# A change to a kernel

A Trainium2 kernel in raw Bass. Each change is traced through the code before it is run; then its result is given, and at the end why.

## The inputs

From the reference program:

~~~python
kernel_name = 'mk_flamingo_gated_d1_seqx_r8_055a3b'
~~~

The reference program's inputs, by name, type and shape:

~~~text
x: float32 [4, 256, 256]
ctx_2048: float32 [4, 256, 256]
g_xattn: float32 [1]
g_ffn: float32 [1]
L0_xattn_ln_w: float32 [256]
L0_xattn_ln_b: float32 [256]
L0_xattn_wq: float32 [2048, 256]
L0_xattn_wq_scale: float32 []
L0_xattn_q_in_scale: float32 [256]
L0_xattn_wqx: float32 [2048, 256]
L0_xattn_wqx_scale: float32 []
L0_xattn_qx_in_scale: float32 [256]
L0_xattn_wk: float32 [1024, 256]
L0_xattn_wk_scale: float32 []
L0_xattn_k_in_scale: float32 [256]
L0_xattn_wv: float32 [1024, 256]
L0_xattn_wv_scale: float32 []
L0_xattn_v_in_scale: float32 [256]
L0_xattn_w_kv_x: float32 [2048, 256]
L0_xattn_qln_w: float32 [128]
L0_xattn_qln_b: float32 [128]
L0_xattn_kln_w: float32 [128]
L0_xattn_kln_b: float32 [128]
L0_xattn_qxln_w: float32 [128]
L0_xattn_qxln_b: float32 [128]
L0_xattn_kxln_w: float32 [128]
L0_xattn_kxln_b: float32 [128]
L0_xattn_wproj: float32 [256, 4096]
L0_xattn_proj_w_scale: float32 []
L0_xattn_proj_in_scale: float32 []
L0_xattn_proj_smooth: float32 [4096]
L0_ffn_w_gate: float32 [256, 8]
L0_ffn_w1: float32 [8, 256, 512]
L0_ffn_w3: float32 [8, 256, 512]
L0_ffn_w2: float32 [8, 512, 256]
~~~

## The kernel

This version passes the check below. Parts that the changes do not touch are left out, as marked.

~~~python
from contextlib import ExitStack
import concourse.bass as bass
from concourse import mybir
P = 128
F32, F32R = mybir.dt.float32, mybir.dt.float32r
BF16, F16, I16 = mybir.dt.bfloat16, mybir.dt.float16, mybir.dt.int16
ALU = mybir.AluOpType
ACT = mybir.ActivationFunctionType
AX = mybir.AxisListType.X
EPS = 1e-5
FP8_MAX = 448.0
GRID = 2.0 ** -8
CLIP = FP8_MAX * GRID
ROUND7 = 1.5 * 2.0 ** 23 * 2.0 ** 7
WHOLE = 1.5 * 2.0 ** 23
C_LNW, C_LNB, C_INS, C_HLN, C_SMOOTH, C_SCAL = 0, 2, 4, 12, 20, 52
N_COLS = 60
S_WQ, S_WQX, S_WK, S_WV, S_PROJ, S_PIN, S_GX, S_GF = range(8)
def attention(nc, x, ctxT, wT, wkvT, wpT, cols, eye, acc, attn_gate, ident, col, half, spare, row_norm):
    B, S, H = x.shape
    T = B * S
    NT = T // P
    KT = H // P
    ST = S // P
    D = P
    G = 8
    BLK = 8 * D
    NC_C = 6
    HC = 2 * S
    es = ExitStack()
    with es:
        def sb(name, shape, dt=F32):
            return es.enter_context(nc.sbuf_tensor(name, shape, dt))
        def sem(name):
            return es.enter_context(nc.semaphore(name))
        def bank(name):
            return es.enter_context(nc.psum_tensor(name, [P, 512], F32))
        inv_in = sb("inv_in", [P, 8])
        inv_smooth = sb("inv_smooth", [P, 32])
# ... lines 40 to 53 stand in the diff
        w_raw = spare[:].rearrange("p (k c) -> p k c", k=KT)
        x1 = spare[:].rearrange("p (t h) -> p t h", t=NT)
        x1_stat6 = sb("x1_stat6", [P, NT, 6])
        x1_mv = sb("x1_mv", [P, NT, 2])
        x1_rstd = sb("x1_rstd", [P, NT])
        w_sum = sb("w_sum", [P, KT, NC_C])
        w_scale = sb("w_scale", [P, KT, 8])
        w_mean = sb("w_mean", [P, KT, NC_C])
        w_ring = sb("w_ring", [P, 2, 2, KT, BLK], F32R)
# ... lines 63 to 72 stand in the diff
        v_lo = sb("v_lo", [P, B, ST, 2 * D], F32R)
# ... lines 74 to 80 stand in the diff
        y16 = sb("y16", [P, 2, 2 * S], F16)
        cq = sb("cq", [P, 2, 2, 2 * S], F32R)
        gate = sb("gate", [P, 4])
        pj_a, pj_b = bank("pj_a"), bank("pj_b")
# ... lines 85 to 95 stand in the diff
        wp_hi_done, wp_ready = sem("wp_hi_done"), sem("wp_ready")
        pj_done, stats_ready, var_eps, rstd_ready, normq_done, normkv_done = (
            sem("pj_done"), sem("stats_ready"), sem("var_eps"), sem("rstd_ready"),
            sem("normq_done"), sem("normkv_done"))
        tq_done, aff_done, qhi_done, khi_done, ksplit_done, qsplit_done, xsplit_done = (
            sem("tq_done"), sem("aff_done"), sem("qhi_done"), sem("khi_done"), sem("ksplit_done"),
            sem("qsplit_done"), sem("xsplit_done"))
        scores_done, max_done, exp_done, rsum_ready, probs_ready = (
            sem("scores_done"), sem("max_done"), sem("exp_done"), sem("rsum_ready"), sem("probs_ready"))
# ... lines 105 to 120 stand in the diff
            return not isinstance(unit, int) or unit < U
        def later(g, par, b, by):
            n = b + by
            return (g + n // B, (par + n // B) % 2, n % B)
        block = es.enter_context(nc.Block())
        def steps(eng, step):
            for g in range(G):
                for b in range(B):
                    step(g, g % 2, b)
        @block.sync
        def _(sp):
# ... lines 132 to 134 left out
            def load_w(g):
                for blk, src, at, n in ((0, wq_v, g * 2 * D, 2), (2, wq_v, g * 2 * D + 2 * G * D, 2),
                                        (4, wq_v, g * D + 4 * G * D, 1), (7, wq_v, g * D + 5 * G * D, 1),
                                        (5, wkv_v, g * D, 1), (6, wkv_v, g * D + G * D, 1)):
                    sp.dma_start(w_raw[:, :, blk * D:(blk + n) * D],
                                 src[:, :, bass.ds(at, n * D)]).then_inc(w_loaded, 16)
            def load_wp(g):
# ... lines 142 to 152 stand in the diff
                sp.sem_inc(sync_gate, 1)
                load_w(g)
                sp.wait_ge(wp_ready, g)
                sp.sem_inc(sync_gate, 1)
                load_wp(g)
            sp.wait_ge(w_ready, G)
            sp.dma_start(x1, x.rearrange("b (s p) h -> p (b s) h", p=P)).then_inc(x_reloaded, 16)
        @block.tensor
        def _(pe):
            def project_q(v, par, b, st, to=pj_a, free=None):
                n = 2 * v + st if free is None else free
                t0 = (b * ST + st) * P
                if above(n, 0):
                    pe.wait_ge(normq_done, n)
                for typ, c0 in ((0, 0), (1, 2 * D)):
                    for i, (k, part) in enumerate(((0, 0), (0, 1), (1, 0), (1, 1))):
                        m = pe.matmul(to[:, c0:c0 + 2 * D], xq[:, typ, k, t0:t0 + P],
                                      w_ring[:, par, part, k, c0:c0 + 2 * D], start=i == 0, stop=i == 3)
                m.then_inc(pj_done, 1)
            def project_kv(v, par, b, st, to=pj_b, free=None):
                n = 2 * v + st if free is None else free
                t0 = (b * ST + st) * P
                if above(n, 0):
                    pe.wait_ge(normkv_done, n)
                for typ, c0, o0 in ((2, 4 * D, 0), (3, 7 * D, 3 * D)):
                    for i, (k, part) in enumerate(((0, 0), (0, 1), (1, 0), (1, 1))):
                        pe.matmul(to[:, o0:o0 + D], xq[:, typ, k, t0:t0 + P],
                                  w_ring[:, par, part, k, c0:c0 + D], start=i == 0, stop=i == 3)
                trio = [(k, c, part) for k in range(KT) for c, part in ((ctx_hi, 0), (ctx_hi, 1), (ctx_lo, 0))]
                for i, (k, c, part) in enumerate(trio):
                    m = pe.matmul(to[:, D:3 * D], c[:, k, t0:t0 + P], w_ring[:, par, part, k, 5 * D:7 * D],
                                  start=i == 0, stop=i == len(trio) - 1)
                m.then_inc(pj_done, 1)
# ... lines 186 to 201 left out
            def turn_probs(u, a, st):
                f = 4 * u + 2 * a + st
                pe.wait_ge(probs_ready, f + 1)
                if above(f, 0):
                    pe.wait_ge(ptlo_done, f)
                for kt in range(ST):
                    for h in range(2):
# ... lines 209 to 223 stand in the diff
                if above(2 * u + a, 0):
                    pe.wait_ge(o_read, 2 * u + a)
                vc = (1 - a) * D
                trio = [(kt, l, r) for kt in range(ST) for l, r in ((v_hi, pt_hi), (v_lo, pt_hi), (v_hi, pt_lo))]
                for i, (kt, l, r) in enumerate(trio):
                    m = pe.matmul(o_bank[:], l[:, b, kt, vc:vc + D],
# ... lines 230 to 232 left out
            def out_project(g, par, b, u, st):
                if st == 0:
# ... lines 235 to 237 left out
                    if above(u, 0):
                        pe.wait_ge(acc_read, u)
                n = 0
                for a in range(2):
                    for h in range(2):
                        for part in range(2):
                            m = pe.matmul(acc_bank[:, st * H:(st + 1) * H],
                                          cq[:, b % 2, a, h * S + st * P:h * S + (st + 1) * P],
                                          wp_ring[:, par, part, 2 * a + h, :], start=n == 0, stop=n == 7)
# ... lines 247 to 272 stand in the diff
                bh = later(g, par, b, 1)[2]
                g1, p1, b1 = later(g, par, b, -1)
                g2, p2, b2 = later(g, par, b, -2)
                if above(u, 0):
                    turn_probs(u - 1, 1, 0)
                scores(u, b, 0, 0)
# ... lines 279 to 284 stand in the diff
                    project_q(u + 2, pv, bv, 0)
                if above(u, 0):
                    turn_probs(u - 1, 1, 1)
                if below(u + 2):
                    project_kv(u + 2, pv, bv, 0)
                if above(u, 1):
# ... lines 291 to 315 left out
        def _(act):
            def square_q(v, st, src=pj_a):
                act.wait_ge(pj_done, 2 * (2 * v + st) + 1)
# ... lines 319 to 321 left out
            def square_kv(v, b, st, src=pj_b):
                act.wait_ge(pj_done, 2 * (2 * v + st) + 2)
# ... lines 324 to 326 left out
                if st == 0 and above(v, B - 1):
                    act.wait_ge(pv_done, 2 * v - 2 * B + 2)
                act.copy(v_hi[:, b, st, :], src[:, 2 * D:4 * D]).then_inc(stats_ready, 1)
            def exps(u, a, st):
                f = 4 * u + 2 * a + st
                act.wait_ge(max_done, f + 1)
                if above(f, 1):
                    act.wait_ge(pt_done, f - 1)
                for h in range(2):
                    e = act.activation(probs[:, st, h * S:(h + 1) * S], s_bank[st][:, h * S:(h + 1) * S], ACT.Exp,
                                       bias=nmax[:, st, h:h + 1], accum_out=psumm[:, st, h:h + 1])
                e.then_inc(exp_done, 1)
            def probs_hi(u, a, st):
# ... lines 340 to 350 stand in the diff
                n = 2 * u + a
                act.wait_ge(pv_done, n + 1)
                if not isinstance(n, int):
                    act.sem_inc(act_gate, 1)
                if above(n, 1):
                    act.wait_ge(clip_done, n - 1)
                    if not isinstance(n, int):
                        act.sem_inc(act_gate, 1)
                for h in range(2):
                    m = act.activation(y_bf[:, a, h * S:(h + 1) * S], o_bank[:, h * S:(h + 1) * S], ACT.Copy,
# ... lines 361 to 388 stand in the diff
                    act.wait_ge(stats_ready, n)
                if n >= 2:
# ... lines 391 to 409 stand in the diff
                    c = 2 * b + place if g > 0 else (b - 1) * 9 + 2 * place
                    for n in ((c,) if g > 0 else (c, c + 1)):
                        if 0 <= n < 4:
                            weights_hi(g + 1, (g + 1) % 2, n)
            def step(g, par, b):
                u = 4 * g + b
                bv = (b + 2) % B
# ... lines 417 to 448 left out
        def _(dve):
            def head_bc(r, n):
                return r.rearrange("p (n o) -> p n o", o=1).broadcast_to([P, n, D])
            def normalise_q(v, b, st, src=pj_a):
                dve.wait_ge(rstd_ready, 2 * v + st + 1)
                dve.tensor_tensor(qn[:, b % 2, st, 0:4 * D].rearrange("p (n d) -> p n d", d=D),
                                  src[:].rearrange("p (n d) -> p n d", d=D), head_bc(rstd[:, st, 0:4], 4),
                                  ALU.mult).then_inc(normq_done, 1)
            def normalise_kv(v, b, st, src=pj_b):
                dve.wait_ge(rstd_ready, 2 * v + st + 1)
                dve.tensor_tensor(qn[:, b % 2, st, 4 * D:6 * D].rearrange("p (n d) -> p n d", d=D),
                                  src[:, 0:2 * D].rearrange("p (n d) -> p n d", d=D),
                                  head_bc(rstd[:, st, 4:6], 2), ALU.mult)
                dve.tensor_tensor(v_lo[:, b, st, :], src[:, 2 * D:4 * D], v_hi[:, b, st, :].bitcast(F32),
                                  ALU.subtract).then_inc(normkv_done, 1)
            def split_heads(u, b, i):
                c = slice(*((0, HC), (2 * HC, 3 * HC), (HC, 2 * HC))[i])
                if i == 1:
                    dve.wait_ge(aff_done, 3 * u + 2)
                    dve.tensor_copy(qk_hi[:, b % 2, c], qk[:, c]).then_inc(khi_done, 1)
                    dve.wait_ge(khi_done, u + 1)
                else:
                    dve.wait_ge(qhi_done, 2 * u + 1 + i // 2)
                dve.tensor_tensor(qk_lo[:, b % 2, c], qk[:, c], qk_hi[:, b % 2, c].bitcast(F32),
                                  ALU.subtract).then_inc((qsplit_done, ksplit_done, xsplit_done)[i], 1)
# ... lines 474 to 477 left out
            def row_sum(u, a, st):
                dve.wait_ge(exp_done, 4 * u + 2 * a + st + 1)
                dve.reciprocal(rsum[:, st, :], psumm[:, st, :]).then_inc(rsum_ready, 1)
            def probs_lo(u, a, st):
                dve.wait_ge(pthi_done, 4 * u + 2 * a + st + 1)
                c = slice(st * P, (st + 1) * P)
                dve.tensor_tensor(pt_lo[:, :, c], pt_bank[:].rearrange("p (n s) -> p n s", n=4),
                                  pt_hi[:, :, c].bitcast(F32), ALU.subtract).then_inc(ptlo_done, 1)
            def quantise(u, a):
                n = 2 * u + a
                if above(n, 1):
                    dve.wait_ge(cq_done, n - 1)
                dve.wait_ge(o_read, n + 1)
                dve.tensor_scalar(y16[:, a, :], y_bf[:, a, :], -CLIP, CLIP, ALU.max, ALU.min).then_inc(clip_done, 1)
                dve.wait_ge(clip_done, n + 1)
                dve.tensor_scalar(y16[:, a, :].bitcast(I16), y16[:, a, :].bitcast(I16), ROUND7, -ROUND7,
                                  ALU.add, ALU.add).then_inc(grid_done, 1)
# ... lines 495 to 501 stand in the diff
                dve.wait_ge(gated, 3)
                dve.wait_ge(acc_read, U - B + b + 1)
                for t in tiles:
                    dve.scalar_tensor_tensor(x1[:, t, :], acc[:, t, :], attn_gate[:, 0:1], x1[:, t, :],
                                             ALU.mult, ALU.add).then_inc(x1_ready, 1)
                for t in tiles:
                    dve.wait_ge(x1_ready, t + 1)
                    dve.bn_stats(x1_stat6[:, t, :], x1[:, t, :]).then_inc(x1_stats, 1)
                for t in tiles:
                    dve.wait_ge(x1_stats, t + 1)
                    dve.bn_aggr(x1_mv[:, t, :], x1_stat6[:, t, :]).then_inc(x1_mean, 1)
            def x1_normalise(b):
                dve.wait_ge(x1_rstd_ready, b + 1)
                for t in range(b * ST, (b + 1) * ST):
                    dve.tensor_scalar(acc[:, t, :], x1[:, t, :], x1_mv[:, t, 0:1], x1_rstd[:, t:t + 1],
                                      ALU.subtract, ALU.mult).then_inc(row_norm, 1)
            def sum_weights(g, k):
# ... lines 519 to 532 stand in the diff
                    m.then_inc(w_centred, 1)
            def weights_lo(g, par, c):
                dve.wait_ge(w_hi_done, 4 * g + c + 1)
                k, c0 = c // 2, (c % 2) * BLK // 2
                m = dve.tensor_tensor(w_ring[:, par, 1, k, c0:c0 + BLK // 2], w_raw[:, k, c0:c0 + BLK // 2],
# ... lines 538 to 617 stand in the diff
                if b == 2 and g + 2 < G and place > 0:
                    sum_weights(g + 2, place)
                if b == 3 and g + 2 < G:
                    centre_weights(g + 2, 0, ((0, 1, 2, 3), (4, 5, 7))[place])
                if b == 0 and g > 0 and g + 1 < G:
                    centre_weights(g + 1, 1, ((0, 1, 2, 3), (4, 5, 7))[place])
# ... lines 624 to 693 left out
        def _(pool):
# ... lines 695 to 698 left out
            def power(v, st):
                n = 2 * v + st
                wait(stats_ready, n + 1)
                pool.tensor_scalar(rstd[:, st, 0:6], ssq[:, st, 0:6], EPS, 1.0, ALU.add, ALU.mult).then_inc(var_eps, 1)
                wait(var_eps, n + 1)
                pool.tensor_tensor(rstd[:, st, 0:6], rstd[:, st, 0:6], half[:, 0:6], ALU.pow).then_inc(rstd_ready, 1)
# ... lines 705 to 711 left out
            def heads_hi(u, b, i):
                wait(aff_done, 3 * u + i + 1)
                c = slice(i // 2 * HC, (i // 2 + 1) * HC)
                pool.tensor_scalar(qk_hi[:, b % 2, c], qk[:, c], 1.0, 1.0, ALU.mult, ALU.mult).then_inc(qhi_done, 1)
            def widen(u, b, a):
                wait(grid_done, 2 * u + a + 1)
                if above(u, 1):
                    wait(out_done, u - 1)
                pool.tensor_scalar(cq[:, b % 2, a, :], y16[:, a, :], 1.0 / GRID, 1.0, ALU.mult, ALU.mult)\
                    .then_inc(cq_done, 1)
            def x1_power(b):
                pool.wait_ge(x1_mean, (b + 1) * ST)
                r = x1_rstd[:, b * ST:(b + 1) * ST]
                pool.tensor_scalar(r, x1_mv[:, b * ST:(b + 1) * ST, 1], EPS, 1.0, ALU.add, ALU.mult).then_inc(x1_eps, 1)
                pool.wait_ge(x1_eps, b + 1)
                pool.tensor_tensor(r, r, half[:, 0:ST], ALU.pow).then_inc(x1_rstd_ready, 1)
            def wp_hi(g, par, a):
                if a == 0:
                    wait(wp_loaded, 32 * (g + 1))
                    if above(g, 1):
                        wait(out_done, 4 * (g - 1))
                n = slice(2 * a, 2 * a + 2)
                pool.tensor_scalar(wp_ring[:, par, 0, n], wp_raw[:, n], 1.0, 1.0, ALU.mult, ALU.mult).then_inc(wp_hi_done, 1)
            def wp_lo(g, par, a):
                wait(wp_hi_done, 2 * g + a + 1)
                n = slice(2 * a, 2 * a + 2)
                m = pool.tensor_tensor(wp_ring[:, par, 1, n], wp_raw[:, n], wp_ring[:, par, 0, n].bitcast(F32),
# ... lines 739 to 772 stand in the diff
                b1, bh = (b - 1) % B, (b + 1) % B
                prep = below(4 * g + 4)
                if above(u, 0):
# ... lines 776 to 781 stand in the diff
                if isinstance(u, int) and u == U - 1:
                    x1_power(0)
                if below(u + 1):
                    heads_hi(u + 1, bh, 0)
# ... lines 786 to 789 left out
                if above(u, 0):
                    widen(u - 1, b1, 1)
# ... lines 792 to 797 stand in the diff
            steps(pool, step)
            scale_probs(U - 1, 1, 1)
            widen(U - 1, B - 1, 0)
            x1_power(B - 3)
            x1_power(B - 2)
            widen(U - 1, B - 1, 1)
            x1_power(B - 1)
def experts(nc, w_gate, w1, w3, w2, tables, out, acc, attn_gate, ident, col, half, spare, row_norm, x_hat, row_sum, SLOTS):
    NT, H = acc.shape[1:]
    E, _, I = w1.shape
    KT, IT = H // P, I // P
    TOP = 2
    CAP = 30.0
    es = ExitStack()
    with es:
        def sb(name, shape, dt=F32):
            return es.enter_context(nc.sbuf_tensor(name, shape, dt))
        def sem(name):
            return es.enter_context(nc.semaphore(name))
# ... lines 817 to 835 left out
        before = sb("before", [P, P], BF16)
# ... lines 837 to 898 left out
        def _(sp):
# ... lines 900 to 921 left out
        def _(pe):
# ... lines 923 to 957 left out
            for i in range(KT * NT // 4):
                k, t0 = i % KT, 4 * (i // KT)
# ... lines 960 to 1014 left out
        def _(act):
# ... lines 1016 to 1018 left out
            for i in range(KT * NT // 4):
                k, t0 = i % KT, 4 * (i // KT)
# ... lines 1021 to 1023 left out
            act.activation(cap[:], y_bank[0][:, 0:NT * E].rearrange("p (t e) -> p t e", e=E), ACT.Tanh,
                           scale=1.0 / CAP).then_inc(capped, 1)
# ... lines 1026 to 1047 left out
        def _(dve):
# ... lines 1049 to 1142 left out
        def _(pool):
# ... lines 1144 to 1167 left out
def block_kernel(nc, x, ctxT, wT, wkvT, wpT, cols, eye, w_gate, w1, w3, w2, tables, out):
    B, S, H = x.shape
    slots = slot_count(B * S, w1.shape[0])
    x_hat = nc.dram_tensor("x_hat", [B * S + P, H], F32).ap()
    row_sum = nc.dram_tensor("row_sum", [B * S + P, H], F32).ap()
    with (
        nc.sbuf_tensor("acc", [P, B * S // P, H], F32) as acc,
        nc.sbuf_tensor("attn_gate", [P, 1], F32) as attn_gate,
        nc.sbuf_tensor("ident", [P, P], F32) as ident,
        nc.sbuf_tensor("col", [P, N_COLS], F32) as col,
        nc.sbuf_tensor("half", [P, 8], F32) as half,
        nc.sbuf_tensor("spare", [P, B * S // P * H], F32) as spare,
# ... lines 1180 to 1183 left out
def table_columns(experts, slots, rows):
    at, firsts = 0, []
# ... lines 1186 to 1232 left out
~~~

## The check

Each version is built for the chip and then run in the instruction-level simulator with its race detector on. The run must end, and the outputs must be finite and agree with the reference within bounds. A version can fail by a data race, a semaphore race, a deadlock, NaN or inf, wrong values, a read of memory that it has not written, or a refusal by the build. The simulator fills memory that was never written with NaN and refuses most reads of bytes that still belong to an earlier tile.

## Change 1, to the kernel above

~~~diff
--- before.py
+++ after.py
@@ -40,14 +40,11 @@
         head_w = sb("head_w", [P, 8])
         stat6 = sb("stat6", [P, NT, 6])
         mv = sb("mv", [P, NT, 2])
-        lnr = sb("lnr", [P, 5, NT])
+        lnr = sb("lnr", [P, NT])
+        in_scale = sb("in_scale", [P, 8])
+        in_shift = sb("in_shift", [P, 8])
         QN = 2 * ST * NC_C * D
-        TH = T // 2
-        start = sb("start", [P, QN // 2 + KT * TH + 3 * TH // 2 + NC_C * D // 2])
-        ctx_raw = start[:, 0:KT * T].rearrange("p (k t) -> p k t", k=KT)
-        lnT = [start[:, i * QN // 2:i * QN // 2 + KT * TH].rearrange("p (k t) -> p k t", k=KT) for i in range(2)]
-        ybf_in, *y16_in = [start[:, QN // 2 + KT * TH + i * TH // 2:QN // 2 + KT * TH + (i + 1) * TH // 2]
-                           .bitcast((BF16, F16, F16)[i]) for i in range(3)]
+        start = sb("start", [P, QN + NC_C * D // 2])
         xq = sb("xq", [P, 4, KT, T], F32R)
         ctx_hi = sb("ctx_hi", [P, KT, T], F32R)
         ctx_lo = sb("ctx_lo", [P, KT, T], F32R)
@@ -63,10 +60,12 @@
         wp_raw = sb("wp_raw", [P, 4, H])
         wp_ring = sb("wp_ring", [P, 2, 2, 4, H], F32R)
         qn = start[:, 0:QN].rearrange("p (u s c) -> p u s c", u=2, s=ST)
-        sq_junk = start[:, QN // 2 + KT * TH + 3 * TH // 2:].bitcast(BF16).rearrange("p (n d) -> p n d", d=D)
+        sq_junk = start[:, QN:].bitcast(BF16).rearrange("p (n d) -> p n d", d=D)
         ssq = sb("ssq", [P, ST, 8])
         rstd = sb("rstd", [P, ST, 8])
-        qk = sb("qk", [P, 3 * HC])
+        shared = sb("shared", [P, 2 * 2 * S + 3 * HC])
+        qk = shared[:, 2 * 2 * S:]
+        ctx_raw = shared[:, 0:KT * T].rearrange("p (k t) -> p k t", k=KT)
         qk_hi = sb("qk_hi", [P, 2, 3 * HC], F32R)
         qk_lo = sb("qk_lo", [P, 2, 3 * HC], F32R)
         v_hi = sb("v_hi", [P, B, ST, 2 * D], F32R)
@@ -74,7 +73,7 @@
         nmax = sb("nmax", [P, 2, 2])
         psumm = sb("psumm", [P, 2, 2])
         rsum = sb("rsum", [P, 2, 2])
-        probs = sb("probs", [P, 2, 2 * S])
+        probs = shared[:, 0:2 * 2 * S].rearrange("p (s t) -> p s t", s=2)
         pt_hi = sb("pt_hi", [P, ST * 2, S], F32R)
         pt_lo = sb("pt_lo", [P, ST * 2, S], F32R)
         y_bf = sb("y_bf", [P, 2, 2 * S], BF16)
@@ -85,11 +84,14 @@
         s_bank = [bank("s_0"), bank("s_1")]
         t_bank = [bank("t_0"), bank("t_1")]
         o_bank, acc_bank = bank("o_bank"), bank("acc_bank")
-        cols_loaded, x_loaded, ctx_loaded = sem("cols_loaded"), sem("x_loaded"), sem("ctx_loaded")
+        cols_loaded = sem("cols_loaded")
+        x_loaded = [sem(f"x_loaded_{c}") for c in range(3)]
+        ctx_loaded = [sem(f"ctx_loaded_{c}") for c in range(3)]
         w_loaded, wp_loaded = sem("w_loaded"), sem("wp_loaded")
         consts_ready, ln_stats, ln_chain, ln_rstd = sem("consts_ready"), sem("ln_stats"), sem("ln_chain"), sem("ln_rstd")
-        z_ready, zt_done, ln_ready = sem("z_ready"), sem("zt_done"), sem("ln_ready")
+        z_ready, zt_done = sem("z_ready"), sem("zt_done")
         xq_y, xq_clip, xq_grid, xq_ready = sem("xq_y"), sem("xq_clip"), sem("xq_grid"), sem("xq_ready")
+        first_centred = sem("first_centred")
         ctx_hi_done, ctx_split = sem("ctx_hi_done"), sem("ctx_split")
         w_summed, w_centred = sem("w_summed"), sem("w_centred")
         w_hi_done, w_ready = sem("w_hi_done"), sem("w_ready")
@@ -105,16 +107,29 @@
         pt_done, pthi_done, ptlo_done = sem("pt_done"), sem("pthi_done"), sem("ptlo_done")
         pv_done, o_read, clip_done, grid_done, cq_done = (
             sem("pv_done"), sem("o_read"), sem("clip_done"), sem("grid_done"), sem("cq_done"))
-        out_done, acc_read, acc_zero = sem("out_done"), sem("acc_read"), sem("acc_zero")
+        out_done, acc_read = sem("out_done"), sem("acc_read")
         gated, x_reloaded, x1_ready = sem("gated"), sem("x_reloaded"), sem("x1_ready")
         x1_stats, x1_mean, x1_eps, x1_rstd_ready = sem("x1_stats"), sem("x1_mean"), sem("x1_eps"), sem("x1_rstd_ready")
         act_gate, w_meaned, w_scales_ready = sem("act_gate"), sem("w_meaned"), sem("w_scales_ready")
-        ones_set = sem("ones_set")
+        ones_set, inverted = sem("ones_set"), sem("inverted")
         pool_gate, sync_gate, var_eps0 = sem("pool_gate"), sem("sync_gate"), sem("var_eps0")
         W_DMAS = 6
         U = B * G
         pt_bank, hd_bank = t_bank
         early_banks = ((pj_a, pj_b), s_bank, (o_bank, acc_bank), (pj_a, pj_b))
+        chunks = ((0, 2), (2, 4), (4, 8))
+        y_bf_all = y_bf[:].rearrange("p a s -> p (a s)")
+        y16_all = y16[:].rearrange("p a s -> p (a s)")
+        def input_tile(n):
+            c = min(n // 8, 2)
+            i, w, slots = n - 8 * c, (chunks[c][1] - chunks[c][0]) * P, 4 if c < 2 else 2
+            typ, k, slot = i // KT, i % KT, i % slots
+            src = t_bank[c][:, k * w:(k + 1) * w] if c < 2 else t_bank[k][:]
+            slot = slice(slot * w, (slot + 1) * w)
+            to = xq[:, typ, k, chunks[c][0] * P:chunks[c][1] * P]
+            return c, typ * KT + k, src, y_bf_all[:, slot], y16_all[:, slot], to
+        def slot_users(n):
+            return n - 3 if n < 16 else (14, 16)[n - 16] if n < 18 else n - 1
         def above(value, least):
             return not isinstance(value, int) or value > least
         def below(unit):
@@ -142,11 +157,21 @@
                 for a in range(2):
                     sp.dma_start(wp_raw[:, 2 * a:2 * a + 2, :],
                                  wp_v[:, bass.ds(g * 2 + a * 2 * G, 2), :]).then_inc(wp_loaded, 16)
-            sp.dma_start(acc[:], x.rearrange("b (s p) h -> p (b s) h", p=P)).then_inc(x_loaded, 16)
+            def load_x(c):
+                t = slice(*chunks[c])
+                sp.dma_start(acc[:, t], x.rearrange("b (s p) h -> p (b s) h", p=P)[:, t]).then_inc(x_loaded[c], 16)
+            def load_ctx(c):
+                t = slice(chunks[c][0] * P, chunks[c][1] * P)
+                sp.dma_start(ctx_raw[:, :, t], ctxT.rearrange("(k p) t -> p k t", p=P)[:, :, t]).then_inc(ctx_loaded[c], 16)
+            load_x(0)
             sp.dma_start(col[:], cols).then_inc(cols_loaded, 16)
             sp.dma_start(ident[:], eye).then_inc(cols_loaded, 16)
-            sp.dma_start(ctx_raw, ctxT.rearrange("(k p) t -> p k t", p=P)).then_inc(ctx_loaded, 16)
+            load_x(1)
             load_w(0)
+            load_ctx(0)
+            load_ctx(1)
+            load_x(2)
+            load_ctx(2)
             load_wp(0)
             with sp.Fori(1, G) as g:
                 sp.wait_ge(w_ready, g)
@@ -209,15 +234,15 @@
                         c = (kt * 2 + h) * P
                         m = pe.transpose(pt_bank[:, c:c + P], probs[:, st, h * S + kt * P:h * S + (kt + 1) * P], ident[:])
                 m.then_inc(pt_done, 1)
-            def turn_heads(u, b, i):
+            def turn_heads(u, b, i, to=hd_bank):
                 if i < 2:
                     pe.wait_ge((normq_done, normkv_done)[i], 2 * u + 2)
-                if above(3 * u + i, 0):
+                if u > 0:
                     pe.wait_ge(aff_done, 3 * u + i)
                 for j, blk in enumerate(((0, 1), (4, 5), (2, 3))[i]):
                     for st in range(ST):
                         c = (j * ST + st) * P
-                        m = pe.transpose(hd_bank[:, c:c + P], qn[:, b % 2, st, blk * D:(blk + 1) * D], ident[:])
+                        m = pe.transpose(to[:, c:c + P], qn[:, b % 2, st, blk * D:(blk + 1) * D], ident[:])
                 m.then_inc(tq_done, 1)
             def values(u, b, a):
                 pe.wait_ge(ptlo_done, 4 * u + 2 * a + 2)
@@ -247,26 +272,36 @@
                             n += 1
                 if st == ST - 1:
                     m.then_inc(out_done, 1)
+            def turn_input(c):
+                pe.wait_ge(z_ready, c + 1)
+                if c == 2:
+                    pe.wait_ge(xq_y, 16)
+                for k in range(KT):
+                    for j, t in enumerate(range(*chunks[c])):
+                        to = t_bank[c][:, (k * 2 + j) * P:(k * 2 + j + 1) * P] if c < 2 else t_bank[k][:, j * P:(j + 1) * P]
+                        m = pe.transpose(to, acc[:, t, k * P:(k + 1) * P], ident[:])
+                m.then_inc(zt_done, 1)
             pe.wait_ge(cols_loaded, 32)
-            for i in range(KT * NT // 4):
-                k, t0 = i % KT, 4 * (i // KT)
-                pe.wait_ge(z_ready, t0 + 4)
-                if i >= 2:
-                    pe.wait_ge(ln_ready, i - 1)
-                for j in range(4):
-                    m = pe.transpose(t_bank[i % 2][:, j * P:(j + 1) * P], acc[:, t0 + j, k * P:(k + 1) * P], ident[:])
-                m.then_inc(zt_done, 1)
-            pe.wait_ge(xq_ready, 4 * KT)
-            pe.wait_ge(ctx_split, 1)
+            turn_input(0)
+            turn_input(1)
+            pe.wait_ge(xq_ready, 8)
             pe.wait_ge(w_ready, 1)
-            for n in range(3):
-                project_q(n // ST, 0, n // ST, n % ST, *early_banks[n][:1], 0)
-                project_kv(n // ST, 0, n // ST, n % ST, *early_banks[n][1:], 0)
+            for n in range(2):
+                project_q(0, 0, 0, n, early_banks[n][0], 0)
+                if n == 0:
+                    pe.wait_ge(ctx_split, 1)
+                project_kv(0, 0, 0, n, early_banks[n][1], 0)
+            turn_input(2)
+            pe.wait_ge(xq_ready, 16)
+            pe.wait_ge(ctx_split, 2)
+            project_q(1, 0, 1, 0, o_bank, 0)
+            project_kv(1, 0, 1, 0, acc_bank, 0)
             project_q(1, 0, 1, 1, pj_a, 1)
             project_kv(1, 0, 1, 1, pj_b, 1)
-            for i in range(3):
-                turn_heads(0, 0, i)
-            pe.wait_ge(xq_ready, 8 * KT)
+            turn_heads(0, 0, 0, s_bank[0])
+            turn_heads(0, 0, 1, s_bank[1])
+            pe.wait_ge(xq_y, 24)
+            turn_heads(0, 0, 2)
             def step(g, par, b):
                 u = 4 * g + b
                 gv, pv, bv = later(g, par, b, 2)
@@ -279,6 +314,9 @@
                 scores(u, b, 0, 1)
                 if below(u + 1):
                     turn_heads(u + 1, bh, 0)
+                if u == 0:
+                    pe.wait_ge(xq_ready, 24)
+                    pe.wait_ge(ctx_split, 3)
                 if below(u + 2):
                     if bv == 0:
                         pe.wait_ge(w_ready, gv + 1)
@@ -340,11 +378,11 @@
                 act.wait_ge(pt_done, 4 * u + 2 * a + st + 1)
                 act.copy(pt_hi[:, :, st * P:(st + 1) * P],
                          pt_bank[:].rearrange("p (n s) -> p n s", n=4)).then_inc(pthi_done, 1)
-            def affine(u, i):
+            def affine(u, i, src=hd_bank):
                 act.wait_ge(tq_done, 3 * u + i + 1)
                 at = (0, 2 * HC, HC)[i]
                 for w, c0, n in (((0, 0, HC),), ((2, 0, S), (3, S, S)), ((1, 0, HC),))[i]:
-                    m = act.activation(qk[:, at + c0:at + c0 + n], hd_bank[:, c0:c0 + n], ACT.Identity,
+                    m = act.activation(qk[:, at + c0:at + c0 + n], src[:, c0:c0 + n], ACT.Identity,
                                        scale=head_w[:, 2 * w:2 * w + 1], bias=head_w[:, 2 * w + 1:2 * w + 2])
                 m.then_inc(aff_done, 1)
             def smooth(g, u, a):
@@ -361,28 +399,27 @@
                                        scale=inv_smooth[:, bass.ds(g * 2 + a * 16 + h, 1)])
                 m.then_inc(o_read, 1)
             def weights_hi(g, par, c):
-                act.wait_ge(w_centred, 2 * g + 1 + c // 2)
-                if c == 0:
-                    if above(g, 1):
-                        act.wait_ge(pj_done, 16 * (g - 1))
+                if g == 0:
+                    act.wait_ge((w_centred, first_centred)[c // 2], 1)
+                else:
+                    act.wait_ge(w_centred, 2 * g + c // 2)
+                if c == 0 and g > 1:
+                    act.wait_ge(pj_done, 16 * (g - 1))
                 k, c0 = c // 2, (c % 2) * BLK // 2
                 act.copy(w_ring[:, par, 0, k, c0:c0 + BLK // 2], w_raw[:, k, c0:c0 + BLK // 2]).then_inc(w_hi_done, 1)
             act.wait_ge(cols_loaded, 32)
             act.activation(gate[:, 0:1], col[:, C_SCAL + S_GX:C_SCAL + S_GX + 1], ACT.Tanh).then_inc(gated, 1)
-            act.wait_ge(ctx_loaded, 16)
-            act.copy(ctx_hi[:], ctx_raw).then_inc(ctx_hi_done, 1)
-            act.wait_ge(ctx_split, 1)
-            for i in range(KT * NT // 4):
-                half_i, k = i // KT, i % KT
-                act.wait_ge(zt_done, i + 1)
-                act.activation(lnT[half_i][:, k, :], t_bank[i % 2][:], ACT.Identity,
-                               scale=col[:, C_LNW + k:C_LNW + k + 1],
-                               bias=col[:, C_LNB + k:C_LNB + k + 1]).then_inc(ln_ready, 1)
-            def widen_in(n):
-                half_i, typ, k = n // (4 * KT), n // KT % 4, n % KT
-                act.wait_ge(xq_grid, n + 1)
-                act.activation(xq[:, typ, k, half_i * TH:(half_i + 1) * TH], y16_in[n % 2], ACT.Copy,
-                               scale=1.0 / GRID).then_inc(xq_ready, 1)
+            def affine_in(n):
+                c, col_i, src, to, _, _ = input_tile(n)
+                act.wait_ge(zt_done, c + 1)
+                if n >= 4:
+                    act.wait_ge(xq_clip, slot_users(n))
+                act.activation(to, src, ACT.Identity, scale=in_scale[:, col_i:col_i + 1],
+                               bias=in_shift[:, col_i:col_i + 1]).then_inc(xq_y, 1)
+            def split_ctx(c):
+                act.wait_ge(ctx_loaded[c], 16)
+                t = slice(chunks[c][0] * P, chunks[c][1] * P)
+                act.copy(ctx_hi[:, :, t], ctx_raw[:, :, t]).then_inc(ctx_hi_done, 1)
             def square(n):
                 v, st = n // ST, n % ST
                 if n >= 1:
@@ -391,19 +428,32 @@
                     act.wait_ge(rstd_ready, n - 1)
                 square_q(v, st, early_banks[n][0])
                 square_kv(v, v, st, early_banks[n][1])
-            for n in range(4 * KT):
-                widen_in(n)
-                if n in (4, 6):
-                    weights_hi(0, 0, n - 4)
-                    weights_hi(0, 0, n - 3)
             act.wait_ge(consts_ready, 1)
-            for n in range(4 * KT, 8 * KT):
-                widen_in(n)
-                if n in (4 * KT + 3, 4 * KT + 6):
-                    square(n % (4 * KT) // 3 - 1)
+            for n in range(8):
+                affine_in(n)
+            split_ctx(0)
+            for n in range(8, 12):
+                affine_in(n)
+            weights_hi(0, 0, 0)
+            weights_hi(0, 0, 1)
+            for n in range(12, 16):
+                affine_in(n)
+            weights_hi(0, 0, 2)
+            weights_hi(0, 0, 3)
+            split_ctx(1)
+            square(0)
+            split_ctx(2)
+            square(1)
+            for n in range(16, 20):
+                affine_in(n)
+            act.wait_ge(ctx_split, 2)
+            affine(0, 0, s_bank[0])
+            affine(0, 1, s_bank[1])
+            for n in range(20, 24):
+                affine_in(n)
             square(2)
-            for i in range(3):
-                affine(0, i)
+            act.wait_ge(ctx_split, 3)
+            affine(0, 2)
             square(3)
             def prepare(g, b, place):
                 if g + 1 < G and b < 2:
@@ -495,7 +545,10 @@
             def accumulate(u, b):
                 dve.wait_ge(out_done, u + 1)
                 a = acc[:, b * ST:(b + 1) * ST, :].rearrange("p s h -> p (s h)")
-                dve.tensor_tensor(a, acc_bank[:], a, ALU.add).then_inc(acc_read, 1)
+                if u < B:
+                    dve.tensor_copy(a, acc_bank[:]).then_inc(acc_read, 1)
+                else:
+                    dve.tensor_tensor(a, acc_bank[:], a, ALU.add).then_inc(acc_read, 1)
             def x1_tiles(b):
                 tiles = range(b * ST, (b + 1) * ST)
                 dve.wait_ge(x_reloaded, 16)
@@ -519,14 +572,14 @@
                 dve.wait_ge(w_loaded, 16 * W_DMAS * (g + 1))
                 dve.tensor_reduce(w_sum[:, k], w_raw[:, k, 0:NC_C * D].rearrange("p (n d) -> p n d", d=D), AX,
                                   ALU.add).then_inc(w_summed, 1)
-                dve.wait_ge(w_summed, KT * g + k + 1)
-                dve.tensor_scalar(w_mean[:, k], w_sum[:, k], 1.0 / D, None, ALU.mult).then_inc(w_meaned, 1)
+                dve.wait_ge(w_summed, KT * g + (1 - k if g == 0 else k) + 1)
+                dve.tensor_scalar(w_mean[:, k], w_sum[:, k], -1.0 / D, None, ALU.mult).then_inc(w_meaned, 1)
             def centre_weights(g, k, blocks):
-                dve.wait_ge(w_meaned, KT * g + k + 1)
+                dve.wait_ge(w_meaned, KT * g + (1 - k if g == 0 else k) + 1)
                 for n in blocks:
                     w = w_raw[:, k, n * D:(n + 1) * D]
                     if n < NC_C:
-                        m = dve.tensor_scalar(w, w, w_mean[:, k, n:n + 1], w_scale[:, k, n:n + 1], ALU.subtract, ALU.mult)
+                        m = dve.tensor_scalar(w, w, w_mean[:, k, n:n + 1], w_scale[:, k, n:n + 1], ALU.add, ALU.mult)
                     else:
                         m = dve.tensor_scalar(w, w, w_scale[:, k, n:n + 1], None, ALU.mult)
                 if n == 7:
@@ -538,80 +591,104 @@
                                       w_ring[:, par, 0, k, c0:c0 + BLK // 2].bitcast(F32), ALU.subtract)
                 if c == 3:
                     m.then_inc(w_ready, 1)
-            dve.memset(half[:], -0.5)
+            def row_stats(c):
+                tiles = range(*chunks[c])
+                dve.wait_ge(x_loaded[c], 16)
+                for t in tiles:
+                    dve.bn_stats(stat6[:, t, :], acc[:, t, :]).then_inc(ln_chain, 1)
+                dve.wait_ge(ln_chain, tiles[-1] + 1)
+                for t in tiles:
+                    m = dve.bn_aggr(mv[:, t, :], stat6[:, t, :])
+                m.then_inc(ln_stats, 1)
+            def row_normalise(c):
+                dve.wait_ge(ln_rstd, c + 1)
+                for t in range(*chunks[c]):
+                    m = dve.tensor_scalar(acc[:, t, :], acc[:, t, :], mv[:, t, 0:1], lnr[:, t:t + 1], ALU.subtract, ALU.mult)
+                m.then_inc(z_ready, 1)
+            def clip_in(n):
+                _, _, _, y, to, _ = input_tile(n)
+                dve.wait_ge(xq_y, n + 1)
+                if n >= 4:
+                    dve.wait_ge(xq_ready, slot_users(n))
+                dve.tensor_scalar(to, y, -CLIP, CLIP, ALU.max, ALU.min).then_inc(xq_clip, 1)
+            def round_in(n):
+                to = input_tile(n)[4].bitcast(I16)
+                dve.wait_ge(xq_clip, n + 1)
+                dve.tensor_scalar(to, to, ROUND7, -ROUND7, ALU.add, ALU.add).then_inc(xq_grid, 1)
+            def quantise_in(first, last):
+                for n in range(first, last):
+                    clip_in(n)
+                    if n > first:
+                        round_in(n - 1)
+                round_in(last - 1)
+            def ctx_rest(c):
+                dve.wait_ge(ctx_hi_done, c + 1)
+                t = slice(chunks[c][0] * P, chunks[c][1] * P)
+                dve.tensor_tensor(ctx_lo[:, :, t], ctx_raw[:, :, t], ctx_hi[:, :, t].bitcast(F32),
+                                  ALU.subtract).then_inc(ctx_split, 1)
+            dve.memset(half[:], -0.5).then_inc(ones_set, 1)
             dve.memset(w_scale[:], 1.0).then_inc(ones_set, 1)
-            dve.wait_ge(x_loaded, 16)
-            for t in range(NT):
-                dve.bn_stats(stat6[:, t, :], acc[:, t, :]).then_inc(ln_chain, 1)
-            dve.wait_ge(ln_chain, NT)
-            for t in range(NT):
-                m = dve.bn_aggr(mv[:, t, :], stat6[:, t, :])
-            m.then_inc(ln_stats, 1)
+            row_stats(0)
             dve.wait_ge(cols_loaded, 32)
-            dve.reciprocal(inv_in[:], col[:, C_INS:C_INS + 8])
-            dve.reciprocal(inv_smooth[:], col[:, C_SMOOTH:C_SMOOTH + 32]).then_inc(ln_chain, 1)
+            dve.reciprocal(inv_in[:], col[:, C_INS:C_INS + 8]).then_inc(inverted, 1)
+            dve.reciprocal(inv_smooth[:], col[:, C_SMOOTH:C_SMOOTH + 32]).then_inc(inverted, 1)
             for i in range(4):
-                m = dve.tensor_scalar(head_w[:, 2 * i:2 * i + 2], col[:, C_HLN + 2 * i:C_HLN + 2 * i + 2],
-                                      float(D) ** -0.5 if i < 2 else 1.0, None, ALU.mult)
-            dve.wait_ge(ln_chain, NT + 1)
-            dve.tensor_scalar(inv_in[:], inv_in[:], GRID, None, ALU.mult)
-            dve.tensor_scalar(inv_smooth[:], inv_smooth[:], GRID, None, ALU.mult).then_inc(consts_ready, 1)
-            dve.wait_ge(ones_set, 1)
+                dve.tensor_scalar(head_w[:, 2 * i:2 * i + 2], col[:, C_HLN + 2 * i:C_HLN + 2 * i + 2],
+                                  float(D) ** -0.5 if i < 2 else 1.0, None, ALU.mult)
+            dve.wait_ge(inverted, 2)
+            dve.tensor_scalar(inv_smooth[:], inv_smooth[:], GRID, None, ALU.mult)
+            for i in range(4):
+                v = inv_in[:, i * KT:(i + 1) * KT]
+                dve.scalar_tensor_tensor(in_scale[:, i * KT:(i + 1) * KT], v, GRID, col[:, C_LNW:C_LNW + KT], ALU.mult, ALU.mult)
+                m = dve.scalar_tensor_tensor(in_shift[:, i * KT:(i + 1) * KT], v, GRID, col[:, C_LNB:C_LNB + KT],
+                                             ALU.mult, ALU.mult)
+            m.then_inc(consts_ready, 1)
+            row_normalise(0)
+            dve.wait_ge(ones_set, 2)
             for i, blks in enumerate(((0, 1), (2, 3), (4,), (7,))):
                 for n in blks:
                     m = dve.tensor_tensor(w_scale[:, :, n], col[:, C_INS + i * KT:C_INS + (i + 1) * KT],
                                           col[:, C_SCAL + i:C_SCAL + i + 1].broadcast_to([P, KT]), ALU.mult)
             m.then_inc(w_scales_ready, 1)
-            dve.wait_ge(ctx_hi_done, 1)
-            dve.tensor_tensor(ctx_lo[:], ctx_raw, ctx_hi[:].bitcast(F32), ALU.subtract).then_inc(ctx_split, 1)
-            dve.wait_ge(ln_rstd, 1)
-            for t in range(NT):
-                dve.tensor_scalar(acc[:, t, :], acc[:, t, :], mv[:, t, 0:1], lnr[:, 4, t:t + 1],
-                                  ALU.subtract, ALU.mult).then_inc(z_ready, 1)
+            row_stats(1)
+            quantise_in(0, 3)
+            row_normalise(1)
+            quantise_in(3, 5)
             dve.wait_ge(w_scales_ready, 1)
-            for k in range(KT):
-                sum_weights(0, k)
-                centre_weights(0, k, (0, 1, 2, 3, 4, 5, 7))
-            dve.wait_ge(consts_ready, 1)
-            def scaled_in(n):
-                half_i, typ_k = n // (4 * KT), n % (4 * KT)
-                dve.wait_ge(ln_ready, half_i * KT + n % KT + 1)
-                dve.tensor_scalar(ybf_in, lnT[half_i][:, n % KT, :], inv_in[:, typ_k:typ_k + 1], CLIP,
-                                  ALU.mult, ALU.min).then_inc(xq_y, 1)
-            def quantise_in(first, last):
-                scaled_in(first)
-                for n in range(first, last):
-                    dve.wait_ge(xq_y, n + 1)
-                    if n >= 2:
-                        dve.wait_ge(xq_ready, n - 1)
-                    dve.tensor_scalar(y16_in[n % 2], ybf_in, -CLIP, None, ALU.max).then_inc(xq_clip, 1)
-                    dve.wait_ge(xq_clip, n + 1)
-                    if n + 1 < last:
-                        scaled_in(n + 1)
-                    dve.tensor_scalar(y16_in[n % 2].bitcast(I16), y16_in[n % 2].bitcast(I16), ROUND7, -ROUND7,
-                                      ALU.add, ALU.add).then_inc(xq_grid, 1)
-            quantise_in(0, 4 * KT)
-            for c in range(4):
-                weights_lo(0, 0, c)
-            quantise_in(4 * KT, 8 * KT)
+            sum_weights(0, 1)
+            sum_weights(0, 0)
+            quantise_in(5, 8)
+            centre_weights(0, 0, (0, 1, 2, 3, 4, 5, 7))
+            ctx_rest(0)
+            quantise_in(8, 10)
+            weights_lo(0, 0, 0)
+            weights_lo(0, 0, 1)
+            row_stats(2)
+            quantise_in(10, 13)
+            weights_lo(0, 0, 2)
+            weights_lo(0, 0, 3)
+            row_normalise(2)
+            quantise_in(13, 16)
+            ctx_rest(1)
             normalise_q(0, 0, 0, early_banks[0][0])
             normalise_kv(0, 0, 0, early_banks[0][1])
-            dve.wait_ge(zt_done, KT * NT // 4)
-            dve.memset(acc[:], 0.0).then_inc(acc_zero, 1)
-            dve.wait_ge(acc_zero, 1)
+            ctx_rest(2)
+            normalise_q(0, 0, 1, early_banks[1][0])
+            normalise_kv(0, 0, 1, early_banks[1][1])
+            quantise_in(16, 20)
+            split_heads(0, 0, 0)
+            split_heads(0, 0, 1)
+            quantise_in(20, 24)
+            normalise_q(1, 1, 0, early_banks[2][0])
+            normalise_kv(1, 1, 0, early_banks[2][1])
+            split_heads(0, 0, 2)
+            normalise_q(1, 1, 1, early_banks[3][0])
+            normalise_kv(1, 1, 1, early_banks[3][1])
             dve.wait_ge(gated, 1)
             dve.tensor_tensor(gate[:, 1:2], col[:, C_SCAL + S_PROJ:C_SCAL + S_PROJ + 1],
                               col[:, C_SCAL + S_PIN:C_SCAL + S_PIN + 1], ALU.mult).then_inc(gated, 1)
             dve.wait_ge(gated, 2)
             dve.tensor_tensor(attn_gate[:], gate[:, 0:1], gate[:, 1:2], ALU.mult).then_inc(gated, 1)
-            normalise_q(0, 0, 1, early_banks[1][0])
-            normalise_kv(0, 0, 1, early_banks[1][1])
-            for i in range(3):
-                split_heads(0, 0, i)
-            dve.wait_ge(xq_ready, 8 * KT)
-            for n in (2, 3):
-                normalise_q(1, 1, n - 2, early_banks[n][0])
-                normalise_kv(1, 1, n - 2, early_banks[n][1])
             def prepare(g, b, place):
                 if g == 0 and b == 0:
                     centre_weights(1, place, (0, 1, 2, 3, 4, 5, 7))
@@ -739,34 +816,44 @@
                                        ALU.subtract)
                 if a == 1:
                     m.then_inc(wp_ready, 1)
-            r1, sq, var2, r2, rr = (lnr[:, i, :] for i in range(5))
-            v = mv[:, :, 1]
-            pool.wait_ge(ln_stats, 1)
-            pool.tensor_scalar(r1, v, EPS, 1.0, ALU.add, ALU.mult).then_inc(var_eps0, 1)
-            pool.wait_ge(var_eps0, 1)
-            pool.tensor_tensor(r1, r1, half[:], ALU.pow).then_inc(var_eps0, 1)
-            pool.wait_ge(var_eps0, 2)
-            pool.tensor_tensor(sq, r1, r1, ALU.mult).then_inc(var_eps0, 1)
-            pool.wait_ge(var_eps0, 3)
-            pool.tensor_tensor(var2, sq, v, ALU.mult).then_inc(var_eps0, 1)
-            pool.wait_ge(var_eps0, 4)
-            pool.tensor_scalar(var2, var2, EPS, 1.0, ALU.add, ALU.mult).then_inc(var_eps0, 1)
-            pool.wait_ge(var_eps0, 5)
-            pool.tensor_tensor(r2, var2, half[:], ALU.pow).then_inc(var_eps0, 1)
-            pool.wait_ge(var_eps0, 6)
-            pool.tensor_tensor(rr, r1, r2, ALU.mult).then_inc(ln_rstd, 1)
-            pool.wait_ge(cols_loaded, 32)
-            for a in range(2):
-                wp_hi(0, 0, a)
-            for a in range(2):
-                wp_lo(0, 0, a)
+            def row_power(c):
+                t = slice(*chunks[c])
+                pool.wait_ge(ln_stats, c + 1)
+                pool.tensor_scalar(lnr[:, t], mv[:, t, 1], 1.0 + EPS, EPS * EPS, ALU.mult, ALU.add).then_inc(var_eps0, 1)
+                pool.wait_ge(var_eps0, c + 1)
+                pool.tensor_tensor(lnr[:, t], lnr[:, t], half[:, t], ALU.pow).then_inc(ln_rstd, 1)
+            def widen_in(n):
+                y, to = input_tile(n)[4:]
+                pool.wait_ge(xq_grid, n + 1)
+                pool.tensor_scalar(to, y, 1.0 / GRID, 1.0, ALU.mult, ALU.mult).then_inc(xq_ready, 1)
+            pool.wait_ge(ones_set, 1)
+            row_power(0)
+            row_power(1)
+            for n in range(6):
+                widen_in(n)
+            pool.wait_ge(w_meaned, 1)
+            pool.wait_ge(w_scales_ready, 1)
+            for n in (0, 1, 2, 3, 4, 5):
+                w = w_raw[:, 1, n * D:(n + 1) * D]
+                pool.tensor_scalar(w, w, w_mean[:, 1, n:n + 1], w_scale[:, 1, n:n + 1], ALU.add, ALU.mult)
+            pool.tensor_scalar(w_raw[:, 1, 7 * D:8 * D], w_raw[:, 1, 7 * D:8 * D], w_scale[:, 1, 7:8], 1.0, ALU.mult,
+                               ALU.mult).then_inc(first_centred, 1)
+            for n in range(6, 10):
+                widen_in(n)
+            row_power(2)
+            for n in range(10, 16):
+                widen_in(n)
             power(0, 0)
+            pool.wait_ge(normkv_done, 1)
             power(0, 1)
-            pool.wait_ge(normkv_done, 1)
+            for n in range(16, 20):
+                widen_in(n)
+            heads_hi(0, 0, 0)
+            for n in range(20, 24):
+                widen_in(n)
+            pool.wait_ge(normkv_done, 2)
             power(1, 0)
-            heads_hi(0, 0, 0)
             heads_hi(0, 0, 2)
-            pool.wait_ge(normkv_done, 2)
             power(1, 1)
             def step(g, par, b):
                 u = 4 * g + b
@@ -776,6 +863,8 @@
                     scale_probs(u - 1, 1, 1)
                     heads_hi(u, b, 2)
                     widen(u - 1, b1, 0)
+                if u < 2:
+                    wp_hi(0, 0, u)
                 if prep:
                     if b >= 2:
                         wp_hi(g + 1, 1 - par, b - 2)
@@ -792,6 +881,8 @@
                 scale_probs(u, 1, 0)
                 if below(u + 2):
                     power(u + 2, 1)
+                if u < 2:
+                    wp_lo(0, 0, u)
                 if prep:
                     if b >= 2:
                         wp_lo(g + 1, 1 - par, b - 2)
~~~

### Trace

1. The hunks in order.
   - `lnr` shrinks to [P, NT]; `in_scale` and `in_shift` are new; `start` loses its input buffers.
   - `shared` holds `probs` and `qk`, with `ctx_raw` laid over them.
   - Semaphores: `x_loaded` and `ctx_loaded` become three each, `first_centred` and `inverted` are new, `ln_ready` and `acc_zero` go.
   - `input_tile` and `slot_users` put the input tiles into `y_bf` and `y16`.
   - Loads come in chunks of 2, 2 and 4 row tiles.
   - PE: `turn_input` into `t_bank`, first heads turned through `s_bank`, new waits at u = 0.
   - ACT: `affine_in`, `split_ctx`, new counts in `weights_hi`.
   - DVE: first `accumulate` copies, weight sums for g = 0 run k = 1 first, the mean is negated, new prologue.
   - Pool: shorter rstd, `widen_in`, centring of k = 1, `wp_hi` and `wp_lo` in steps 0 and 1.

2. Sizes. The tile shapes give B = 4, S = 256, T = 1024, NT = 8, KT = 2, HC = 512. `start` goes from 1536+1024+768+384 = 3712 columns to 3072+384 = 3456. `shared` is 1024+1536 = 2560, exactly the old `probs` plus `qk`. SBUF use shrinks. The net semaphore growth is four.

3. Does `qk` destroy context still unread? `ctx_raw` is columns 0:2048 and `qk` starts at 1024, so `qk[0:1024]` is context k = 1. `affine(0, 0)` writes `qk[0:512]`, context t 0:512, chunks 0 and 1. ACT has passed `act.wait_ge(ctx_split, 2)`. `affine(0, 1)` writes `qk[1024:1536]`, beyond the overlay. `affine(0, 2)` writes `qk[512:1024]`, context t 512:1024, after `act.wait_ge(ctx_split, 3)`. `probs` is written later on ACT. The DVE reads precede those counts, and the DMA writes precede `ctx_hi_done`. Closed.

4. Slot reuse. For n < 16 four slots of 256 columns serve n % 4; affine n = 4 waits `xq_clip` 1, tile 0's clip. n = 16 takes columns 0:512, used by 12 and 13, and waits 14; n = 17 takes those of 14 and 15 and waits 16; n = 18 waits 17, and n = 23 waits 22, the clip of 21. The same numbers on `xq_ready` protect `y16` from Pool's reads. `round_in(n)` waits `xq_clip` n+1, closing the DVE read-after-write. Both tensors have 1024 columns, so every slice fits.

5. PSUM. `turn_input(0)` fills `t_bank[0]`, `turn_input(1)` fills `t_bank[1]`. `turn_input(2)` rewrites both after `xq_y` 16, when ACT has read tiles 0 to 15. `turn_heads(0,0,2)` enters `t_bank[1]` after `xq_y` 24. `turn_heads(0,0,0,s_bank[0])` needs `normq_done` 2, and that normalise followed ACT's square through `stats_ready` and `rstd_ready`. The kv twin has `normkv_done` 2. The waits in `scores` are left out; q and k split results can exist only after `affine` has read both `s_bank`s. `project_q(1,0,1,1,pj_a,1)` waits `normq_done` 1.

6. Inputs to projections. b = 0 needs t 0:256, chunk 0: `xq_ready` 8 and `ctx_split` 1. b = 1 needs t 256:512: 16 and 2. The first b = 2 projection in step 0 comes after 24 and 3. No read of unwritten `xq` remains.

7. Weights at g = 0. `sum_weights(0,1)` waits `w_summed` 0+0+1 = 1, then k = 0 waits 2. Pool waits `w_meaned` 1, the mean of k = 1, and `w_scales_ready` 1, which follows both memsets. DVE centres k = 0 after `w_meaned` 2. `w_centred` becomes 1, `first_centred` 1; chunks 0 and 1 wait on the former, 2 and 3 on the latter. For g = 1, DVE centres k = 0 and k = 1, giving counts 2 and 3, matching `2 * g + c // 2`. The negated mean meets `ALU.add`, equal to the old subtract. Does `load_w(1)` overwrite what Pool reads? `w_ready` follows `w_hi_done`, which follows `first_centred`. Closed.

8. Possible circular waits in the prologue. DVE `quantise_in(3,5)`: clip 4 wants `xq_y` 5 (ACT needs `xq_clip` 1) and `xq_ready` 1; Pool has both row powers behind it, as `row_stats(1)` precedes. Pool's widen 5 wants `xq_grid` 6, supplied in `quantise_in(5,8)`, whose clip 7 needs only `xq_ready` 4. `ctx_rest(0)` needs ACT after affine 7 (`xq_clip` 4). `weights_lo(0,0,0)` needs ACT after affine 11 (`xq_clip` 8), reached. Pool `row_power(2)` needs `xq_grid` 10 and then `ln_stats` 3, both before DVE's `row_normalise(2)`. `weights_lo(0,0,2)` needs affine 15, `xq_clip` 12, and `first_centred`: available. `quantise_in(13,16)` needs `xq_ready` 12, after `row_power(2)`.

9. Later part. `normalise_q(0,0,0)` needs ACT `square(0)`, whose PE input needs `w_ready` 1, already given. `normalise_q(0,0,1)` needs `square(1)` after `split_ctx(2)`, which needs only its DMA. Tiles 16 to 19 need `turn_input(2)`: `z_ready` 3 and `xq_y` 16. `split_heads(0,0,0)` needs Pool `heads_hi` after widen 19 and `aff_done` 1, both reachable. Tiles 20 to 23 follow. `square(2)`, `power(1,0)`, `normalise(1,1,0)`, then `affine(0,2)`, `heads_hi(0,0,2)`, `split_heads(0,0,2)`, `square(3)`, `power(1,1)` run without a ring. `rstd` reuse waits `normkv_done` 1 or 2.

10. Arithmetic and constants. Old: r1² · r2² = 1/((v+e)(v/(v+e)+e)) = 1/(v(1+e)+e²), exactly the new scalar pair. `in_scale` is inv·GRID·LNW and `in_shift` inv·GRID·LNB, indexed typ·KT+k on both sides; `inverted` 2 precedes. Clipping to 1.75, exact in BF16, after rounding instead of before changes nothing. Only last-bit fp32 differences can flip a few grid steps. `ln_chain` reaches 2, 4, 8 as waited.

11. `accumulate`: u = 0 to 3 visits each b once with `tensor_copy`, replacing the memset; PE's transposes of `acc` precede `out_done`. Main-loop `y_bf` writes follow `pv_done`, which depends on DVE's `ptlo_done` after tile 23. `y16` is written after `o_read`, behind Pool's `probs_ready`, itself behind widen 23 on Pool. That read is each core's own partitions.

12. `wp_lo(0,0,1)` ends in Pool's step 1. The `out_project` call site is left out. `load_w(1)` precedes the wait on `wp_ready`, so the weight stream is not held.

13. Legality. Pool touches SBUF only; the Trainium skill (GPSIMD reference) forbids only PSUM there. Its new tensor-scalar operands are [P, 1] fp32 columns. Each Pool read-after-write in `row_power` has a `var_eps0` wait.

14. No fault was found. The riskiest access is `affine` writing `qk` over `ctx_raw`, closed by `act.wait_ge(ctx_split, 2)` and `act.wait_ge(ctx_split, 3)`. Remaining doubt sits in the omitted lines and the grid flips. The forecast is a pass.

Verdict before the run: it passes the check (chance of passing: 84 in 100).

### Result

The version passed the check.

## Why change 1 passed

A near version deadlocked:

~~~text
DeadlockException: Deadlock detected!
simulate(): machine quiescent with 27 timeline(s) still parked — deadlock:
  core 0 I-108: parked on SemWait { wait: SyncWait { sync_type: semaphore, id: 128, ant_name: Some("wp_ready"), wait_mode: sem_ge_reg, wait_value: None, wait_reg: Some("SP_SP___fori_68_i_snap_71") }, receive_overhead_ns: 0 }
  core 0 I-254: parked on SemWait { wait: SyncWait { sync_type: semaphore, id: 116, ant_name: Some("xq_y"), wait_mode: sem_ge_imm, wait_value: Some(24), wait_reg: None }, receive_overhead_ns: 29 }
[cut]
~~~

From that version to this one:

~~~diff
--- before.py
+++ after.py
@@ -847,11 +847,11 @@
             pool.wait_ge(normkv_done, 1)
             power(0, 1)
-            widen_in(16)
-            widen_in(17)
+            for n in range(16, 20):
+                widen_in(n)
             heads_hi(0, 0, 0)
+            for n in range(20, 24):
+                widen_in(n)
             pool.wait_ge(normkv_done, 2)
             power(1, 0)
-            for n in range(18, 24):
-                widen_in(n)
             heads_hi(0, 0, 2)
             power(1, 1)
~~~

The easiest place to break is the last eight input tiles, which share two slots. `slot_users(n)` returns n - 1 from n = 18. `clip_in(20)` therefore waits for `xq_ready` 19, the widening of tile 18, and `affine_in(22)` waits for `xq_clip` 21, the clip of tile 20. ACT places `square(2)` after `affine_in(23)`, and Pool's `power(1, 0)` needs `stats_ready` 3, which `square(2)` supplies.

The near version ran `widen_in` 18 to 23 after `power(1, 0)`. The ring follows from the code: Pool waits for `square(2)`, ACT for `xq_clip` 21, DVE for `xq_ready` 19, and Pool alone can supply that. The printed park on `xq_y` 24 is PE's `pe.wait_ge(xq_y, 24)`: `xq_y` stops at 22. The SP park on `wp_ready` is likely downstream, since Pool never reaches its steps. The ACT, DVE and Pool parks are not in the uncut part of the message.

Here `for n in range(16, 20)` puts `widen_in(18)` before `heads_hi(0, 0, 0)`, and `for n in range(20, 24)` comes before `power(1, 0)`. Clips 20 to 23 need `xq_ready` 19 to 22, all supplied without `square(2)`. The rule is in the code: the engine that frees a slot (Pool) may not first wait for work that another engine (ACT) queues behind an instruction that itself waits, here through DVE's clip, for that slot to be freed.

The trace in hindsight. The forecast was right. Step 9 decided it, but thinly. It placed widen 19 before `heads_hi` and had `square(2)` and `power(1,0)` after tiles 20 to 23; for those tiles it wrote only "Tiles 20 to 23 follow", without `xq_ready` 19 to 22 or `xq_clip` 19 to 22. Step 14 named the context overlay as riskiest, not this ring.

Step 13 is false: "Its new tensor-scalar operands are [P, 1] fp32 columns". `row_power` and `widen_in` pass immediates; only the centring of k = 1 passes columns.

Steps 5, 11 and 12 rest partly on left-out lines (`scores`, `scale_probs`, the `out_project` call). The pass settles those and the grid flips of step 10 for the simulator's inputs; the chip was not run.

To carry over. When a prologue interleaves a slot ring over several in-order engines, write out each reuse count up to the last tile, and check that each engine issues its slot-freeing instruction before any wait that depends on the later tiles that need that slot.
